# A change to a kernel

A Trainium2 kernel in raw Bass. Each change is traced through the code before it is run; then its result is given, and at the end why.

## The inputs

From the reference program:

~~~python
kernel_name = 'mk_xattn_seq_d4_seqx_r8_2d4f05'
~~~

The reference program's inputs, by name, type and shape:

~~~text
x: float32 [8, 256, 128]
ctx_768: float32 [8, 64, 96]
L0_xattn_wq1: float32 [128, 1024]
L0_xattn_wk1: float32 [128, 1024]
L0_xattn_wv1: float32 [128, 1024]
L0_xattn_wo1: float32 [1024, 128]
L0_xattn_bo1: float32 [128]
L0_xattn_wq2: float32 [128, 1024]
L0_xattn_wk2: float32 [96, 1024]
L0_xattn_wv2: float32 [96, 1024]
L0_xattn_wo2: float32 [1024, 128]
L0_xattn_bo2: float32 [128]
L0_xattn_w_ff1: float32 [128, 1024]
L0_xattn_b_ff1: float32 [1024]
L0_xattn_w_ff2: float32 [512, 128]
L0_xattn_b_ff2: float32 [128]
L0_xattn_g1: float32 [128]
L0_xattn_b1: float32 [128]
L0_xattn_g2: float32 [128]
L0_xattn_b2: float32 [128]
L0_xattn_g3: float32 [128]
L0_xattn_b3: float32 [128]
L1_xattn_Wq: float32 [128, 128]
L1_xattn_Wk: float32 [128, 96]
L1_xattn_Wv: float32 [128, 96]
L1_xattn_Wo: float32 [128, 128]
L1_xattn_bo: float32 [128]
L2_xattn_pre_w1: float32 [96, 128]
L2_xattn_pre_w2: float32 [128, 128]
L2_xattn_norm_w: float32 [4, 128]
L2_xattn_in_proj_w: float32 [4, 512, 128]
L2_xattn_conv_w: float32 [4, 256, 4]
L2_xattn_conv_b: float32 [4, 256]
L2_xattn_x_proj_w: float32 [4, 40, 256]
L2_xattn_dt_proj_w: float32 [4, 256, 8]
L2_xattn_dt_proj_b: float32 [4, 256]
L2_xattn_A_log: float32 [4, 256, 16]
L2_xattn_D_param: float32 [4, 256]
L2_xattn_out_proj_w: float32 [4, 128, 256]
L2_xattn_final_norm_w: float32 [128]
L3_xattn_ln1_g: float32 [128]
L3_xattn_ln1_b: float32 [128]
L3_xattn_ln2_g: float32 [128]
L3_xattn_ln2_b: float32 [128]
L3_xattn_ln3_g: float32 [128]
L3_xattn_ln3_b: float32 [128]
L3_xattn_Wq1: float32 [128, 1024]
L3_xattn_Wk1: float32 [128, 1024]
L3_xattn_Wv1: float32 [128, 1024]
L3_xattn_Wo1: float32 [1024, 128]
L3_xattn_bo1: float32 [128]
L3_xattn_Wq2: float32 [128, 1024]
L3_xattn_Wk2: float32 [96, 1024]
L3_xattn_Wv2: float32 [96, 1024]
L3_xattn_Wo2: float32 [1024, 128]
L3_xattn_bo2: float32 [128]
L3_xattn_Wff1: float32 [128, 1024]
L3_xattn_bff1: float32 [1024]
L3_xattn_Wff2: float32 [512, 128]
L3_xattn_bff2: float32 [128]
~~~

## The kernel

This version passes the check below. Parts that the changes do not touch are left out, as marked.

~~~python
from contextlib import ExitStack
import concourse.bass as bass
from concourse import mybir
F32 = mybir.dt.float32
F32R = mybir.dt.float32r
ALU = mybir.AluOpType
ACT = mybir.ActivationFunctionType
AX = mybir.AxisListType
P = 128
BATCH, TOKENS, DIM = 8, 256, 128
CTX, CTX_DIM = 64, 96
SEQ = CTX + TOKENS
HEADS = 16
PAIRS = HEADS // 2
FF = 512
STATES, DT_RANK, CONV = 16, 8, 4
INNER = 2
# ... lines 18 to 24 stand in the diff
W_DT, W_X_COLS = 192, 448
V_ALOG, V_CONVB, V_D, V_NORM, V_COLS = 0, 32, 34, 36, 37
DEEP = 4
SPLIT = 6
def program(nc, ins, out):
    ctx = ExitStack()
    with ctx:
        def sb(name, shape, dt=F32):
            return ctx.enter_context(nc.sbuf_tensor(name, shape, dt))
        def sem(name):
            return ctx.enter_context(nc.semaphore(name))
        resid = sb("resid", [P, BATCH, SEQ])
        mean_w = sb("mean_w", [P, P])
        ident = sb("ident", [P, P])
        sel = sb("sel", [P, 32, P], F32R)
        ctxT = sb("ctxT", [CTX_DIM, BATCH * CTX])
        small = sb("small", [P, 64])
        wk1 = sb("wk1", [P, PAIRS, P])
        bq1 = sb("bq1", [P, PAIRS, 2 * P])
        wv1 = sb("wv1", [P, 2 * BANK])
        wo1 = sb("wo1", [P, PAIRS, P])
        wk2 = sb("wk2", [P, PAIRS, CTX_DIM])
        bq2 = sb("bq2", [P, PAIRS, 2 * P])
        wv2 = sb("wv2", [P, PAIRS, CTX_DIM])
        bo2 = sb("bo2", [P, PAIRS, 2 * P])
        wf1 = sb("wf1", [P, 2 * FF])
        wf2 = sb("wf2", [P, 4, P])
        pre1 = sb("pre1", [CTX_DIM, P])
        pre2 = sb("pre2", [P, P])
        conv_w = sb("conv_w", [P, CONV, 2 * P])
        w_z = sb("w_z", [P, 2 * P])
        w_x = sb("w_x", [P, W_X_COLS])
        w_o = sb("w_o", [P, 2 * P])
# ... lines 58 to 63 stand in the diff
        vo2 = sb("vo2", [CTX_DIM, HEADS, P])
        raw_w = m1[:].rearrange("p h c -> p (h c)")[:, 0:2 * P]
        raw_taps = m1[:].rearrange("p h c -> p (h c)")[:, 2 * P:2 * P + CONV * 2 * P].rearrange("p (k c) -> p k c", k=CONV)
        arena = sb("arena", [P, ARENA])
        class Arena:
            def __init__(self):
                self.at = 0
            def take(self, cols, parts=P):
                a = arena[0:parts, self.at:self.at + cols]
                self.at += cols
                assert self.at <= ARENA, self.at
                return a
        ps = ctx.enter_context(nc.psum_tensor("ps", [P, 8, BANK], F32))
# ... lines 77 to 79 left out
        const = phase("const", "pool mean ident sel self_zero")
        SELF = ("fold_full fold_free xb kq kq0 kq1 s_full max exp rinv scaled misc_full misc_free "
                "pt_full0 pt_full1 pt_free0 pt_free1 av ot fold_done")
        CROSS = ("foldm_full foldm_a foldm_d kx_full kx_a kx_d ctxb v_full v_free xb s_full max sub exp sum rinv scaled "
                 "pt_full0 pt_full1 pt_free0 pt_free1 y_full resid")
        FFN = "g_full g_free a_full gelu ff y_full resid"
        LN = "mean cent sq var lnv rstd xhat done"
        ph = {}
        def instances(name, signals, who):
            sems = phase(name, signals)
            for k, (n, folds) in enumerate(who):
                ph[n] = dict(first=(k == 0), seqs=BATCH * k, folds=folds, **sems)
        instances("self", SELF, [("self0", 0), ("self3", PAIRS)])
        instances("cross", CROSS, [("cross0", 0), ("cross1", 16), ("cross3", 24)])
        instances("ff", FFN, [("ff0", 0), ("ff3", 0)])
        ln = phase("ln", LN)
        for k, n in enumerate(("ln01", "ln02", "ln03", "ln31", "ln32", "ln33")):
# ... lines 97 to 103 stand in the diff
               "bo1": 18, "final": 19, "bf01": 20, "bf31": 28}
        def vec(name, n=1, at=0):
            c = VEC[name] + at
            return small[:, c:c + n]
        def tokens(b, n=1):
            if n == 1:
                return resid[:, bass.ds(b, 1), CTX:SEQ].rearrange("p a t -> p (a t)")
            return resid[:, b:b + n, CTX:SEQ]
        block = ctx.enter_context(nc.Block())
        def ln_buffers():
# ... lines 114 to 116 left out
            sq = a.take(4 * BANK).rearrange("p (c t) -> p c t", t=BANK)
            return xn, cent, sq
        def ln_tensor(pe, s, before):
            xn, cent, sq = ln_buffers()
            if before:
                pe.wait_ge(*before)
            for c in range(4):
                nc.tensor.matmul(ps[:, c, :], mean_w[:], tokens(2 * c, 2), start=True, stop=True).then_inc(s["mean"], 1)
            for c in range(4):
                pe.wait_ge(s["sq"], s["k"] + c + 1)
                nc.tensor.matmul(ps[:, 4 + c, :], mean_w[:], sq[:, c, :], start=True, stop=True).then_inc(s["var"], 1)
        def ln_scalar(act, s, before=None):
            xn, cent, sq = ln_buffers()
            for c in range(4):
                act.wait_ge(s["cent"], s["k"] + c + 1)
                nc.scalar.activation(sq[:, c, :], cent[:, c, :], ACT.Square).then_inc(s["sq"], 1)
            for c in range(4):
                act.wait_ge(s["var"], s["k"] + c + 1)
                nc.scalar.activation(ps[:, c, :], ps[:, 4 + c, :], ACT.Ln, bias=EPS).then_inc(s["lnv"], 1)
                act.wait_ge(s["lnv"], s["k"] + c + 1)
                nc.scalar.activation(ps[:, c, :], ps[:, c, :], ACT.Exp, scale=-0.5).then_inc(s["rstd"], 1)
        def ln_vector(dve, s, g, b):
            xn, cent, sq = ln_buffers()
            for c in range(4):
                dve.wait_ge(s["mean"], s["k"] + c + 1)
                nc.vector.tensor_tensor(cent[:, c, :].rearrange("p (a t) -> p a t", a=2), tokens(2 * c, 2),
                                        ps[:, c, :].rearrange("p (a t) -> p a t", a=2), ALU.subtract).then_inc(s["cent"], 1)
            for c in range(4):
                dve.wait_ge(s["rstd"], s["k"] + c + 1)
                nc.vector.scalar_tensor_tensor(cent[:, c, :], cent[:, c, :], vec(g), ps[:, c, :], ALU.mult, ALU.mult).then_inc(s["xhat"], 1)
                dve.wait_ge(s["xhat"], s["k"] + c + 1)
                nc.vector.tensor_scalar(xn[:, 2 * c:2 * c + 2, :].rearrange("p a t -> p (a t)"), cent[:, c, :], vec(b), None, ALU.add).then_inc(s["done"], 1)
# ... lines 149 to 162 left out
        def fold_copy(eng, copy, par, dst, groups, parts, full, freed, past, k, scale):
            pieces, n = fold_pieces(groups)
            dst = dst[:].rearrange("p h c -> p (h c)")
            for g, c in pieces:
                at = g * (HEADS // groups * P) + c
                if k % 2 == par:
                    eng.wait_ge(full, past + k + 1)
                    copy(dst[0:parts, at:at + n], ps[0:parts, k % 4, 0:n], scale).then_inc(freed[par], 1)
                k += 1
            return k
        def act_copy(o, i, scale=1.0):
            return nc.scalar.activation(o, i, ACT.Copy, scale=scale)
        def dve_copy(o, i, scale=1.0):
            return nc.vector.tensor_scalar(o, i, scale, None, ALU.mult) if scale != 1.0 else nc.vector.tensor_copy(o, i)
# ... lines 177 to 191 left out
        def self_tensor(pe, s, lnp, weights):
# ... lines 193 to 198 left out
            with pe.Fori(0, BATCH) as b:
                nb = b + s["seqs"]
                xb, kx, v, p, pt, ot = (B[n] for n in ("xb", "kx", "v", "p", "pt", "ot"))
                x_dyn = B["xn"][:, bass.ds(b, 1), :].rearrange("p a t -> p (a t)")
# ... lines 203 to 215 left out
                def scores(st):
# ... lines 217 to 219 left out
                    for i in range(2):
                        h = 4 * q + 2 * i
                        mm = nc.tensor.matmul(ps[:, 2 * t + i, :], xb[:, t * P:(t + 1) * P], kx[:, h:h + 2, :], start=True, stop=True)
                    mm.then_inc(s["s_full"], 1)
                def transposes(st):
                    q, t = divmod(st, 2)
                    pe.wait_ge(s["scaled"], nb * STEPS + (st + 1))
                    for f, (full, freed) in enumerate(((s["pt_full0"], s["pt_free0"]), (s["pt_full1"], s["pt_free1"]))):
                        pe.wait_ge(freed, nb * STEPS + (st + 1))
                        for i in range(2):
                            for j in range(2):
                                c = (2 * i + j) * P
                                mm = nc.tensor.transpose(ps[:, 4 + f, c:c + P], p[:, t, 2 * f + i, j * P:(j + 1) * P], ident[:])
                        mm.then_inc(full, 1)
                def head_outputs(q):
# ... lines 235 to 237 left out
                    for g in range(2):
                        for j in range(2):
                            for o in range(2):
                                h = 4 * q + 2 * g + o
                                mm = nc.tensor.matmul(ps[64 * o:64 * o + 64, 6, g * TOKENS:(g + 1) * TOKENS], v[:, j, h * 64:(h + 1) * 64],
# ... lines 243 to 245 left out
                for h in range(4):
                    mm = keys(h, ps[:, h // 2, (h % 2) * TOKENS:(h % 2 + 1) * TOKENS])
                mm.then_inc(s["kq"], 1)
                pe.wait_ge(s["exp"], nb * STEPS + STEPS)
                for h in range(4):
                    mm = keys(4 + h, ps[:, 2 + h // 2, (h % 2) * TOKENS:(h % 2 + 1) * TOKENS])
# ... lines 252 to 276 left out
                for g in range(PAIRS):
                    mm = nc.tensor.matmul(ps[:, 7, 0:TOKENS], wo1[:, g, :], ot[:, g, :], start=(g == 0), stop=(g == PAIRS - 1))
                mm.then_inc(s["misc_full"], 1)
        def self_scalar(act, s, lnp):
# ... lines 281 to 284 left out
            with act.Fori(0, BATCH) as b:
# ... lines 286 to 289 left out
                def exps(st):
                    q, t = divmod(st, 2)
                    act.wait_ge(s["max"], nb * STEPS + (st + 1))
                    for i in range(4):
                        e = nc.scalar.activation(p[:, t, i, :], ps[:, 2 * t + i // 2, (i % 2) * TOKENS:(i % 2 + 1) * TOKENS], ACT.Exp,
                                                 bias=B["max"][:, t, i:i + 1], accum_out=B["sum"][:, t, i:i + 1])
# ... lines 296 to 397 left out
        def cross_tensor(pe, s, groups, before, weights):
# ... lines 399 to 412 left out
            with pe.Fori(0, BATCH) as b:
                nb = b + s["seqs"]
                xb, kx, v, p, pt, ctxb = (B[n] for n in ("xb", "kx", "v", "p", "pt", "ctxb"))
                def values(k):
                    pe.wait_ge(s["v_free"], nb * 2 + (k + 1))
                    for o in range(2):
                        mm = nc.tensor.matmul(ps[64 * o:64 * o + 64, 7, :], ctxb, vo[:, 4 * k:4 * k + 4, o, :], start=True, stop=True, skip_group_check=True)
                    mm.then_inc(s["v_full"], 1)
                def scores(t):
                    pe.wait_ge(s["sub"], nb * 2 + (t + 1))
                    for i in range(2):
                        mm = nc.tensor.matmul(ps[:, 2 * t + i, :], xb[:, t * P:(t + 1) * P], kx[:, 8 * i:8 * i + 8, bass.ds(b * CTX, CTX)], start=True, stop=True)
                    mm.then_inc(s["s_full"], 1)
                def transposes(t):
                    pe.wait_ge(s["scaled"], nb * 2 + (t + 1))
                    for f, (full, freed) in enumerate(((s["pt_full0"], s["pt_free0"]), (s["pt_full1"], s["pt_free1"]))):
                        pe.wait_ge(freed, nb * 2 + (t + 1))
                        for i in range(4):
                            g = 4 * f + i
                            mm = nc.tensor.transpose(ps[:, 4 + f, i * P:(i + 1) * P], p[:, t, 2 * g:2 * g + 2, :].rearrange("p h j -> p (h j)"), ident[:])
# ... lines 433 to 445 left out
                for g in range(PAIRS):
                    mm = nc.tensor.matmul(ps[:, 6, 0:TOKENS], v[:, g, :], pt[:, g, :], start=(g == 0), stop=(g == PAIRS - 1))
                mm.then_inc(s["y_full"], 1)
        def cross_scalar(act, s, groups, scale):
            B = cross_buffers()
            k = fold_copy(act, act_copy, 0, m2, groups, CTX_DIM, s["foldm_full"], (s["foldm_a"], s["foldm_d"]), s["folds"], 0, scale)
            fold_copy(act, act_copy, 0, vo2, groups, CTX_DIM, s["foldm_full"], (s["foldm_a"], s["foldm_d"]), s["folds"], k, 1.0)
            for h in range(0, HEADS, 2):
                act.wait_ge(s["kx_full"], 2 * s["seqs"] + h + 1)
                act_copy(B["kx"][:, h, :], ps[:, h % 4, :]).then_inc(s["kx_a"], 1)
            with act.Fori(0, BATCH) as b:
                nb = b + s["seqs"]
                p, pt = B["p"], B["pt"]
                def exps(t):
                    act.wait_ge(s["sub"], nb * 2 + (t + 3))
                    e = p[:, t, :, :].rearrange("p h j -> p (h j)")
                    nc.scalar.activation(e, e, ACT.Exp).then_inc(s["exp"], 1)
                def turn(t):
                    act.wait_ge(s["pt_full1"], nb * 2 + (t + 1))
                    act_copy(pt[:, 4:8, t * P:(t + 1) * P], ps[:, 5, :].rearrange("p (g t) -> p g t", g=4)).then_inc(s["pt_free1"], 1)
                exps(0)
                act.wait_ge(s["v_full"], nb * 2 + 1)
                act_copy(B["v"][:, 0:4, :].rearrange("p g c -> p (g c)"), ps[:, 7, :]).then_inc(s["v_free"], 1)
                exps(1)
                act.wait_ge(s["v_full"], nb * 2 + 2)
                act_copy(B["v"][:, 4:8, :].rearrange("p g c -> p (g c)"), ps[:, 7, :]).then_inc(s["v_free"], 1)
                turn(0)
                turn(1)
        def cross_vector(dve, s, groups, scale, bias):
            B = cross_buffers()
            k = fold_copy(dve, dve_copy, 1, m2, groups, CTX_DIM, s["foldm_full"], (s["foldm_a"], s["foldm_d"]), s["folds"], 0, scale)
            fold_copy(dve, dve_copy, 1, vo2, groups, CTX_DIM, s["foldm_full"], (s["foldm_a"], s["foldm_d"]), s["folds"], k, 1.0)
            for h in range(1, HEADS, 2):
                dve.wait_ge(s["kx_full"], 2 * s["seqs"] + h + 1)
                dve_copy(B["kx"][:, h, :], ps[:, h % 4, :]).then_inc(s["kx_d"], 1)
            for c, n in ((s["v_free"], 1), (s["sub"], 2), (s["pt_free0"], 1), (s["pt_free1"], 1), (s["resid"], 1)) if s["first"] else ():
                dve.sem_inc(c, n)
            with dve.Fori(0, BATCH) as b:
# ... lines 484 to 486 left out
                def shift(t):
# ... lines 488 to 491 left out
                    nc.vector.tensor_tensor(p[:, t, :, :], sc, mx[:, t, :].unsqueeze(2).to_broadcast([P, HEADS, CTX]), ALU.subtract).then_inc(s["sub"], 1)
                def inverse(t):
                    dve.wait_ge(s["exp"], nb * 2 + (t + 1))
                    nc.vector.tensor_reduce(sm[:, t, :], p[:, t, :, :], AX.X, ALU.add).then_inc(s["sum"], 1)
                    dve.wait_ge(s["sum"], nb * 2 + (t + 1))
                    nc.vector.reciprocal(ri[:, t, :], sm[:, t, :]).then_inc(s["rinv"], 1)
                def turn(t):
                    dve.wait_ge(s["pt_full0"], nb * 2 + (t + 1))
                    dve_copy(pt[:, 0:4, t * P:(t + 1) * P], ps[:, 4, :].rearrange("p (g t) -> p g t", g=4)).then_inc(s["pt_free0"], 1)
# ... lines 501 to 507 left out
                nc.vector.scalar_tensor_tensor(tokens(b), ps[:, 6, 0:TOKENS], vec(bias), tokens(b), ALU.add, ALU.add).then_inc(s["resid"], 1)
        def xn_source(b):
            return cross_buffers()["xn"][:, bass.ds(b, 1), :].rearrange("p a t -> p (a t)")
        def cross_pool(pool, s, source, ready):
# ... lines 512 to 515 left out
            with pool.Fori(0, BATCH) as b:
                nb = b + s["seqs"]
                nc.gpsimd.tensor_copy(xb, source(b)).then_inc(s["xb"], 1)
                nc.gpsimd.tensor_copy(ctxb, ctxT[:, bass.ds(b * CTX, CTX)]).then_inc(s["ctxb"], 1)
                for t in range(2):
                    pool.wait_ge(s["rinv"], nb * 2 + (t + 1))
                    nc.gpsimd.tensor_tensor(p[:, t, :, :], p[:, t, :, :], B["rinv"][:, t, :].unsqueeze(2).to_broadcast([P, HEADS, CTX]),
                                            ALU.mult).then_inc(s["scaled"], 1)
# ... lines 524 to 530 left out
        def ff_tensor(pe, s, lnp, weights):
# ... lines 532 to 534 left out
            with pe.Fori(0, BATCH) as b:
                nb = b + s["seqs"]
                x_dyn = xn[:, bass.ds(b, 1), :].rearrange("p a t -> p (a t)")
# ... lines 538 to 544 left out
                pe.wait_ge(s["resid"], nb + 1)
                for m in range(4):
                    pe.wait_ge(s["ff"], nb * 4 + (m + 5))
                    mm = nc.tensor.matmul(ps[:, 6, 0:TOKENS], wf2[:, m, :], prod[:, m, :], start=(m == 0), stop=(m == 3))
                mm.then_inc(s["y_full"], 1)
        def ff_scalar(act, s, lnp, bias):
            xn, gel, prod = ff_buffers()
            act.wait_ge(*lnp["ready"])
            if s["first"]:
                act.sem_inc(s["gelu"], 4)
            with act.Fori(0, BATCH) as b:
                nb = b + s["seqs"]
                for m in range(4):
                    act.wait_ge(s["g_full"], nb * 4 + (m + 1))
                    act.wait_ge(s["ff"], nb * 4 + (m + 1))
                    nc.scalar.activation(gel[:, m, :], ps[:, m, 0:TOKENS], ACT.Gelu, bias=vec(bias, 1, 4 + m)).then_inc(s["gelu"], 1)
        def ff_vector(dve, s, bias, out_bias):
            xn, gel, prod = ff_buffers()
            if s["first"]:
                dve.sem_inc(s["ff"], 4)
            if s["first"]:
                dve.sem_inc(s["resid"], 1)
            with dve.Fori(0, BATCH) as b:
                nb = b + s["seqs"]
                for m in range(4):
                    dve.wait_ge(s["gelu"], nb * 4 + (m + 5))
                    dve.wait_ge(s["a_full"], nb * 4 + (2 * (m // 2) + 2))
                    nc.vector.scalar_tensor_tensor(prod[:, m, :], ps[:, 4 + m // 2, (m % 2) * TOKENS:(m % 2 + 1) * TOKENS], vec(bias, 1, m), gel[:, m, :],
                                                   ALU.add, ALU.mult).then_inc(s["ff"], 1)
                dve.wait_ge(s["y_full"], nb + 1)
                nc.vector.scalar_tensor_tensor(tokens(b), ps[:, 6, 0:TOKENS], vec(out_bias), tokens(b), ALU.add, ALU.add).then_inc(s["resid"], 1)
        def mamba_buffers():
            a = Arena()
# ... lines 578 to 584 stand in the diff
            for n in ("da", "h", "hc"):
                two(n, DEEP)
            B["csb"] = a.take(DEEP * SEQ).rearrange("p (s t) -> p s t", s=DEEP)
            for n in ("sq", "rs", "x96"):
                B[n] = a.take(SEQ)
            B["hn"] = a.take(CONV - 1 + SEQ)
            B["pe"] = whole(B["h"], 0)[:, 0:BATCH * CTX]
            B["pl"] = whole(B["h"], 1)[:, 0:BATCH * CTX]
            return B
        def whole(t, k=0):
            return t[:, k, :, :].rearrange("p i t -> p (i t)")
# ... lines 596 to 605 stand in the diff
            return resid[:, bass.ds(b, 1), :].rearrange("p a t -> p (a t)")
        def mamba_loop(eng, front, states, new_layer=None):
            for n in range(STATES):
                front(n, 0, 0, 0)
            states(0, SPLIT, 0, 0, 0, None, (1, 0, 1))
            def turn(l, b, last):
                k = b if isinstance(b, int) else 0
                g = l * BATCH + b
                def unit(j):
                    if isinstance(b, int) and k + j >= BATCH:
# ... lines 616 to 618 left out
            def run(l, b, par, last):
                g, one, two = turn(l, b, last)
                if new_layer is not None and one is not None and isinstance(b, int) and b == BATCH - 2 and not last:
                    new_layer(l + 1)
                states(SPLIT, STATES, g, l, par, None, one)
# ... lines 624 to 634 left out
                layer(l, False)
            layer(LAYERS - 1, True)
        def mamba_tensor(pe):
            B = mamba_buffers()
            pe.wait_ge(ld["pre"], 32)
            pe.wait_ge(*PREV)
            nc.tensor.matmul(ps[:, 6, :], pre1[:], ctxT[:], start=True, stop=True).then_inc(s["pre_full"], 1)
            pe.wait_ge(s["pre_t"], 1)
            nc.tensor.matmul(ps[:, 7, :], pre2[:], B["pe"], start=True, stop=True).then_inc(s["pre_full"], 1)
# ... lines 644 to 682 stand in the diff
            def reduce(n, g):
                if n == 0:
                    pe.wait_ge(s["y0"], g * 2 + 2)
                pe.wait_ge(s["hc"], g * STATES + (n + DEEP + 1))
                for i in range(2):
                    mm = nc.tensor.matmul(ps_y[:, i, :], ident[:], B["hc"][:, n % DEEP, i, :], start=(n == 0), stop=(n == STATES - 1), skip_group_check=True)
                mm.then_inc(s["yfull"], 1)
            def back(n, g, l, more):
                if n < 2:
                    reduce(STATES - 2 + n, g)
                if n == 4:
                    pe.wait_ge(s["w_o"], l * 16 + 16)
                    pe.wait_ge(s["yg"], g + 1)
                    if more:
                        pe.wait_ge(s["cev"], (g + 1) * STATES + (n + 2))
                    for i in range(2):
                        mm = nc.tensor.matmul(ps_c, w_o[:, i * P:(i + 1) * P], B["y"][:, 0, i, :], start=(i == 0), stop=(i == 1))
                    mm.then_inc(s["o_full"], 1)
                if n == 5 and more:
                    pe.wait_ge(s["resid"], g + (BATCH + 1))
            def states(lo, hi, g, l, p, before, ahead):
                for n in range(lo, hi):
                    if g is not None:
# ... lines 706 to 708 left out
                        if n + 1 < STATES:
# ... lines 710 to 712 left out
                    if g is not None:
                        if n >= 2:
                            reduce(n - 2, g)
                        for m in () if n == 4 and before is not None else (5, 6) if n == 5 and before is not None else (n + 1,) if n + 1 < STATES else ():
# ... lines 717 to 720 left out
        def mamba_scalar(act):
            B = mamba_buffers()
            act.wait_ge(s["pre_full"], 1)
            nc.scalar.activation(B["pe"], ps[:, 6, :], ACT.Exp, scale=-1.0).then_inc(s["pre_e"], 1)
            act.wait_ge(ld["mvec"], 16)
            nc.scalar.activation(nega[:], mvec[:].rearrange("p (l c) -> p l c", c=V_COLS)[:, :, V_ALOG:V_ALOG + 2 * STATES], ACT.Exp).then_inc(s["nega0"], 1)
            act.wait_ge(s["pre_l"], 1)
            nc.scalar.activation(B["pl"], B["pe"], ACT.Ln).then_inc(s["pre_s"], 1)
            act.wait_ge(s["pre_s"], 1)
            nc.scalar.activation(B["pl"], B["pl"], ACT.Exp, scale=-1.0).then_inc(s["pre_s"], 1)
            act.wait_ge(s["nega"], 1)
            def front(n, g, l, p):
# ... lines 733 to 779 stand in the diff
                    if ahead is not None:
                        front(n, ahead[0], ahead[1], (p + 1) % 2)
            mamba_loop(act, front, states)
        def mamba_vector(dve):
            B = mamba_buffers()
            dve.wait_ge(s["pre_e"], 1)
            nc.vector.tensor_scalar(B["pe"], B["pe"], 1e19, 1.0, ALU.min, ALU.add).then_inc(s["pre_l"], 1)
            dve.wait_ge(s["nega0"], 1)
            nc.vector.tensor_scalar(nega[:], nega[:], -1.0, None, ALU.mult).then_inc(s["nega"], 1)
            dve.wait_ge(s["pre_s"], 2)
            nc.vector.tensor_tensor(B["pe"], ps[:, 6, :], B["pl"], ALU.mult).then_inc(s["pre_t"], 1)
            dve.wait_ge(s["pre_full"], 2)
            nc.vector.memset(B["hn"][:, 0:CONV - 1], 0.0).then_inc(s["pre_done"], 1)
            nc.vector.memset(B["x96"][96:P, :], 1.0).then_inc(s["pre_done"], 1)
# ... lines 794 to 839 stand in the diff
                    for i in range(2):
                        nc.vector.scalar_tensor_tensor(B["y"][:, 0, i, :], B["xi"][:, p, i, :], layer_vector(l, V_D + i), ps_y[:, i, :], ALU.mult, ALU.add)\
                            .then_inc(s["y0"], 1)
                if n == 5:
                    dve.wait_ge(s["o_full"], g + 1)
                    nc.vector.tensor_tensor(slot_of(slot), slot_of(slot), ps_c, ALU.add).then_inc(s["resid"], 1)
            def states(lo, hi, g, l, p, before, ahead):
                for n in range(lo, hi):
                    if before is not None:
                        back(n, before[0], before[1], (p + 1) % 2, before[2])
                    if g is not None:
                        if n == 0:
# ... lines 852 to 860 stand in the diff
                    if ahead is not None:
                        front(n, ahead[0], ahead[1], (p + 1) % 2, ahead[2])
            mamba_loop(dve, lambda n, g, l, p: front(n, g, l, p, 0), states)
        def mamba_pool(pool):
# ... lines 865 to 872 stand in the diff
            def front(n, g, l, p, slot):
# ... lines 874 to 888 stand in the diff
            def back(n, g, p):
                if n == 3:
                    pool.wait_ge(s["y0"], g * 2 + 4)
                    pool.wait_ge(s["zs"], g + 1)
                    nc.gpsimd.tensor_tensor(whole(B["y"]), whole(B["y"]), whole(B["zs"], p), ALU.mult).then_inc(s["yg"], 1)
            def states(lo, hi, g, l, p, before, ahead):
                for n in range(lo, hi):
                    if before is not None:
                        back(n, before[0], (p + 1) % 2)
                    if g is not None:
                        pool.wait_ge(s["h"], g * STATES + (n + DEEP + 1))
                        pool.wait_ge(s["cev"], g * STATES + (n + 2))
                        pool.wait_ge(s["yfull"], g * STATES + (n + 1))
                        nc.gpsimd.tensor_tensor(B["hc"][:, n % DEEP], B["h"][:, n % DEEP], B["csb"][:, n % DEEP:n % DEEP + 1, :].to_broadcast([P, 2, SEQ]),
# ... lines 903 to 909 stand in the diff
        def final_tensor(pe):
            sq = arena[:, 0:4 * BANK].rearrange("p (c t) -> p c t", t=BANK)
            for c in range(4):
                pe.wait_ge(fin["sq"], c + 1)
                nc.tensor.matmul(ps[:, c, :], mean_w[:], sq[:, c, :], start=True, stop=True).then_inc(fin["ms"], 1)
        def final_scalar(act):
            sq = arena[:, 0:4 * BANK].rearrange("p (c t) -> p c t", t=BANK)
            act.wait_ge(*DONE)
            for c in range(4):
                nc.scalar.activation(sq[:, c, :].rearrange("p (a t) -> p a t", a=2), tokens(2 * c, 2), ACT.Square).then_inc(fin["sq"], 1)
            for c in range(4):
                act.wait_ge(fin["ms"], c + 1)
                nc.scalar.activation(ps[:, 4 + c, :], ps[:, c, :], ACT.Ln, bias=EPS).then_inc(fin["lnv"], 1)
                act.wait_ge(fin["lnv"], c + 1)
                nc.scalar.activation(ps[:, 4 + c, :], ps[:, 4 + c, :], ACT.Exp, scale=-0.5).then_inc(fin["rs"], 1)
        def final_vector(dve):
            for c in range(4):
                dve.wait_ge(fin["rs"], c + 1)
                nc.vector.scalar_tensor_tensor(tokens(2 * c, 2), tokens(2 * c, 2), vec("final"), ps[:, 4 + c, :].rearrange("p (a t) -> p a t", a=2),
                                               ALU.mult, ALU.mult).then_inc(fin["xn"], 1)
# ... lines 930 to 933 left out
        def resid_done(s):
            return s["resid"], s["seqs"] + BATCH + 1
        @block.sync
        def _(sp):
            sp.dma_start(resid[:, :, CTX:SEQ], ins["x"]).then_inc(ld["x"], 16)
            sp.dma_start(small[:, 0:36], ins["vectors"]).then_inc(ld["small"], 16)
            for dst, n in ((wk1, "wk1_0"), (bq1, "bq1_0"), (wv1, "wv1_0"), (wo1, "wo1_0")):
                sp.dma_start(dst[:], ins[n]).then_inc(ld["self0"], 16)
            sp.dma_start(ctxT[:], ins["ctx"]).then_inc(ld["cross0"], 16)
            for dst, n in ((wk2, "wk2_0"), (bq2, "bq2_0"), (wv2, "wv2_0"), (bo2, "bo2_0")):
                sp.dma_start(dst[:], ins[n]).then_inc(ld["cross0"], 16)
            for dst, n in ((wf1, "wf1_0"), (wf2, "wf2_0")):
                sp.dma_start(dst[:], ins[n]).then_inc(ld["ff0"], 16)
            for dst, n in ((pre1, "pre1"), (pre2, "pre2")):
                sp.dma_start(dst[:], ins[n]).then_inc(ld["pre"], 16)
            sp.wait_ge(*self_done(self0))
            for dst, n in ((wk1, "wk1_3"), (bq1, "bq1_3"), (wv1, "wv1_3"), (wo1, "wo1_3")):
                sp.dma_start(dst[:], ins[n]).then_inc(ld["self3"], 16)
            sp.wait_ge(cross0["foldm_full"], 2 * PAIRS)
            for dst, n in ((wk2, "wk2_1"), (wv2, "wv2_1")):
                sp.dma_start(dst[:].rearrange("p g c -> p (g c)")[:, 0:CTX_DIM], ins[n]).then_inc(ld["cross1"], 16)
            for dst, n in ((bq2, "bq2_1"), (bo2, "bo2_1")):
                sp.dma_start(dst[:], ins[n]).then_inc(ld["cross1"], 16)
            sp.wait_ge(*resid_done(ff0))
            for dst, n in ((wf1, "wf1_3"), (wf2, "wf2_3")):
                sp.dma_start(dst[:], ins[n]).then_inc(ld["ff3"], 16)
            sp.wait_ge(cross1["foldm_full"], 24)
            for dst, n in ((wk2, "wk2_3"), (bq2, "bq2_3"), (wv2, "wv2_3"), (bo2, "bo2_3")):
                sp.dma_start(dst[:], ins[n]).then_inc(ld["cross3"], 16)
            sp.dma_start(mvec[:], ins["mvec"]).then_inc(ld["mvec"], 16)
            def raw_weights(l):
                sp.dma_start(raw_w, ins["mraw"][bass.ds(l, 1), :, :].rearrange("a p c -> p (a c)")).then_inc(mb["raw"], 16)
                sp.dma_start(raw_taps.rearrange("p k c -> p (k c)"), ins["mtaps"][bass.ds(l, 1), :].rearrange("a c -> (a c)").partition_broadcast(P)).then_inc(mb["raw"], 16)
            def layer_weights(dst, n, l, signal):
                sp.dma_start(dst[:], ins[n][bass.ds(l, 1), :, :].rearrange("a p c -> p (a c)")).then_inc(signal, 16)
            raw_weights(0)
            layer_weights(w_z, "mz", 0, mb["w_z"])
            layer_weights(w_x, "mx", 0, mb["w_x"])
            layer_weights(w_o, "mo", 0, mb["w_o"])
            with sp.Fori(1, LAYERS) as l:
                sp.wait_ge(mb["fold"], l)
# ... lines 975 to 981 stand in the diff
            with sp.Fori(0, BATCH) as b:
                sp.wait_ge(ff3["resid"], b + (BATCH + 2))
                sp.dma_start(out[:, bass.ds(b, 1), :], resid[:, bass.ds(b, 1), CTX:SEQ]).then_inc(ld["out"], 16)
            sp.wait_ge(ld["out"], BATCH * 16)
        @block.gpsimd
        def _(pool):
            nc.gpsimd.memset(mean_w[:], 1.0 / DIM).then_inc(const["mean"], 1)
            nc.gpsimd.memset(ident[:], 0.0).then_inc(const["pool"], 1)
            pool.wait_ge(const["pool"], 1)
# ... lines 991 to 1024 left out
        def _(dve):
# ... lines 1026 to 1028 left out
            dve_copy(sel[:], arena[:, SEL_AT:SEL_AT + 32 * P].rearrange("p (n c) -> p n c", c=P)).then_inc(const["sel"], 1)
# ... lines 1030 to 1045 left out
        def _(pe):
# ... lines 1047 to 1055 left out
            pe.wait_ge(const["sel"], 1)
# ... lines 1057 to 1144 left out
~~~

## The check

Each version is built for the chip and then run in the instruction-level simulator with its race detector on. The run must end, and the outputs must be finite and agree with the reference within bounds. A version can fail by a data race, a semaphore race, a deadlock, NaN or inf, wrong values, a read of memory that it has not written, or a refusal by the build. The simulator fills memory that was never written with NaN and refuses most reads of bytes that still belong to an earlier tile.

## Change 1, to the kernel above

~~~diff
--- before.py
+++ after.py
@@ -18,7 +18,7 @@
 LAYERS = 4
 EPS = 1e-5
 BANK = 512
-ARENA = 19203
+ARENA = 19203 + 640
 SEL_AT = 12288
 QUADS = HEADS // 4
 STEPS = 2 * QUADS
@@ -58,6 +58,7 @@
         mvec = sb("mvec", [P, LAYERS * V_COLS])
         nega = sb("nega", [P, LAYERS * 2 * STATES])
         nega_cur = sb("nega_cur", [P, 2, 2 * STATES])
+        conv_b = sb("conv_b", [P, 2, 2])
         x2 = sb("x2", [P, 2, SEQ], F32R)
         m1 = sb("m1", [P, HEADS, P])
         m2 = sb("m2", [CTX_DIM, HEADS, P])
@@ -97,7 +98,7 @@
             ph[n] = dict(k=4 * k, ready=(ln["done"], 4 * k + 4), **ln)
         mb = phase("mamba", "pre_full pre_e pre_l pre_s pre_t pre_done raw w_z w_x w_o fold nega0 nega "
                             "sq ms lnv rs hn conv cv xe xc xl xs xi z_full z ze zc zl zg zs xd_full x96 hi x2 "
-                            "zdt_full a_cur abs e l c q s1 s2 s3 dt u bfull cfull da cev dbu h hc yfull y0 yg o_full resid")
+                            "zdt_full a_cur b_cur abs relu er e l c q s1 s2 dt u bfull cfull da cev dbu h hc yfull y0 yg o_full resid")
         fin = phase("fin", "sq ms lnv rs xn")
         VEC = {"g01": 0, "b01": 1, "g02": 2, "b02": 3, "g03": 4, "b03": 5, "bo01": 6, "bo02": 7, "bf02": 8,
                "g31": 9, "b31": 10, "g32": 11, "b32": 12, "g33": 13, "b33": 14, "bo31": 15, "bo32": 16, "bf32": 17,
@@ -578,7 +579,7 @@
             B = {}
             def two(name, sets=1):
                 B[name] = a.take(sets * 2 * SEQ).rearrange("p (s i t) -> p s i t", s=sets, i=2)
-            for n in ("ex", "ez", "cv", "c", "a", "y"):
+            for n in ("ex", "ez", "cv", "c", "a", "r", "y"):
                 two(n)
             for n in ("xi", "zs", "dt", "u"):
                 two(n, 2)
@@ -596,10 +597,10 @@
         s = mb
         PREV = (ph["cross1"]["resid"], 2 * BATCH + 1)
         ps_dbu = ps[:, 0:2, :].rearrange("p k c -> p (k c)")[:, 0:2 * SEQ]
-        ps_b = ps[:, 2, 0:SEQ]
+        ps_b = (ps[:, 2, 0:SEQ], ps[:, 7, 0:SEQ])
         ps_c = ps[:, 3, 0:SEQ]
         ps_y = ps[:, 4:6, 0:SEQ]
-        ps_front = ps[:, 6:8, 0:SEQ]
+        ps_front = ps[:, 6, 0:SEQ]
         def layer_vector(l, c, n=1):
             return mvec[:, bass.ds(l * V_COLS + c, n)]
         def slot_of(b):
@@ -644,39 +645,45 @@
             def front(n, g, l, p):
                 if n == 0:
                     pe.wait_ge(s["sq"], g + 1)
-                    nc.tensor.matmul(ps_front[:, 0, :], mean_w[:], B["sq"], start=True, stop=True).then_inc(s["ms"], 1)
+                    nc.tensor.matmul(ps_front, mean_w[:], B["sq"], start=True, stop=True).then_inc(s["ms"], 1)
                 if 2 <= n < 6:
                     i, k = divmod(2 * (n - 2), CONV)
                     if n == 2:
                         pe.wait_ge(s["hn"], g + 1)
                         pe.wait_ge(s["fold"], l + 1)
+                    if n == 4:
+                        pe.wait_ge(s["cv"], g * 2 + 1)
                     for k in (k, k + 1):
-                        mm = nc.tensor.matmul(ps_front[:, i, :], conv_w[:, k, i * P:(i + 1) * P], B["hn"][:, k:k + SEQ], start=(k == 0), stop=(k == CONV - 1))
+                        mm = nc.tensor.matmul(ps_front, conv_w[:, k, i * P:(i + 1) * P], B["hn"][:, k:k + SEQ], start=(k == 0), stop=(k == CONV - 1))
                     if k == CONV - 1:
                         mm.then_inc(s["conv"], 1)
                 if n in (6, 7):
                     i = n - 6
                     if i == 0:
                         pe.wait_ge(s["w_z"], l * 16 + 16)
-                    pe.wait_ge(s["cv"], g * 2 + i + 1)
-                    nc.tensor.matmul(ps_front[:, i, :], w_z[:, i * P:(i + 1) * P], B["hn"][:, CONV - 1:], start=True, stop=True).then_inc(s["z_full"], 1)
-                if n == 9:
+                        pe.wait_ge(s["cv"], g * 2 + 2)
+                    else:
+                        pe.wait_ge(s["z"], g * 2 + 1)
+                    nc.tensor.matmul(ps_front, w_z[:, i * P:(i + 1) * P], B["hn"][:, CONV - 1:], start=True, stop=True).then_inc(s["z_full"], 1)
+                if n == 8:
                     pe.wait_ge(s["w_x"], l * 16 + 16)
-                    pe.wait_ge(s["z"], g + 1)
+                    pe.wait_ge(s["z"], g * 2 + 2)
                     pe.wait_ge(s["xi"], g + 1)
                     for i in range(2):
-                        mm = nc.tensor.matmul(ps_front[0:96, 0, :], w_x[:, 96 * i:96 * (i + 1)], B["xi"][:, p, i, :], start=(i == 0), stop=(i == 1))
+                        mm = nc.tensor.matmul(ps_front[0:96, :], w_x[:, 96 * i:96 * (i + 1)], B["xi"][:, p, i, :], start=(i == 0), stop=(i == 1))
                     mm.then_inc(s["xd_full"], 1)
-                if n == 10:
-                    pe.wait_ge(s["x96"], g + 1)
-                    for i in range(2):
-                        mm = nc.tensor.matmul(ps_front[:, i, :], w_x[:, W_DT + i * P:W_DT + (i + 1) * P], B["x96"], start=True, stop=True)
-                    mm.then_inc(s["zdt_full"], 1)
+                if n in (9, 10):
+                    i = n - 9
+                    if i == 0:
+                        pe.wait_ge(s["x96"], g + 1)
+                    else:
+                        pe.wait_ge(s["relu"], g * 2 + 1)
+                    nc.tensor.matmul(ps_front, w_x[:, W_DT + i * P:W_DT + (i + 1) * P], B["x96"], start=True, stop=True).then_inc(s["zdt_full"], 1)
             def broadcast_b(n, g, p):
                 if n == 0:
                     pe.wait_ge(s["x2"], g + 1)
                 pe.wait_ge(s["dbu"], g * STATES + (n + 1))
-                nc.tensor.matmul(ps_b, sel[0:96, n, :], x2[0:96, p, :], start=True, stop=True).then_inc(s["bfull"], 1)
+                nc.tensor.matmul(ps_b[n % 2], sel[0:96, n, :], x2[0:96, p, :], start=True, stop=True).then_inc(s["bfull"], 1)
             def broadcast_c(n, g, p):
                 pe.wait_ge(s["cev"], g * STATES + (n + 1))
                 nc.tensor.matmul(ps_c, sel[0:96, STATES + n, :], x2[0:96, p, :], start=True, stop=True).then_inc(s["cfull"], 1)
@@ -733,47 +740,60 @@
                 ex, ez, a = (whole(B[x]) for x in ("ex", "ez", "a"))
                 if n == 1:
                     act.wait_ge(s["ms"], g + 1)
-                    nc.scalar.activation(B["rs"], ps_front[:, 0, :], ACT.Ln, bias=EPS).then_inc(s["lnv"], 1)
+                    nc.scalar.activation(B["rs"], ps_front, ACT.Ln, bias=EPS).then_inc(s["lnv"], 1)
                     act.wait_ge(s["lnv"], g + 1)
                     nc.scalar.activation(B["rs"], B["rs"], ACT.Exp, scale=-0.5).then_inc(s["rs"], 1)
-                if n == 6:
+                if n in (3, 5):
+                    i = (n - 3) // 2
+                    act.wait_ge(s["conv"], g * 2 + (i + 1))
+                    nc.scalar.activation(B["cv"][:, 0, i, :], ps_front, ACT.Identity, bias=conv_b[:, p, i:i + 1]).then_inc(s["cv"], 1)
+                if n == 5:
                     act.wait_ge(s["cv"], g * 2 + 2)
                     nc.scalar.activation(ex, whole(B["cv"]), ACT.Exp, scale=-1.0).then_inc(s["xe"], 1)
-                if n == 7:
+                if n == 6:
                     act.wait_ge(s["xc"], g + 1)
                     nc.scalar.activation(ex, ex, ACT.Ln).then_inc(s["xl"], 1)
                     act.wait_ge(s["xl"], g + 1)
                     nc.scalar.activation(ex, ex, ACT.Exp, scale=-1.0).then_inc(s["xs"], 1)
-                if n == 9:
-                    act.wait_ge(s["z"], g + 1)
+                if n in (6, 7):
+                    i = n - 6
+                    act.wait_ge(s["z_full"], g * 2 + (i + 1))
+                    act_copy(B["zs"][:, p, i, :], ps_front).then_inc(s["z"], 1)
+                if n == 8:
+                    act.wait_ge(s["z"], g * 2 + 2)
                     nc.scalar.activation(ez, whole(B["zs"], p), ACT.Exp, scale=-1.0).then_inc(s["ze"], 1)
                     act.wait_ge(s["xd_full"], g + 1)
-                    act_copy(B["x96"][0:96, :], ps_front[0:96, 0, :]).then_inc(s["x96"], 1)
+                    act_copy(B["x96"][0:96, :], ps_front[0:96, :]).then_inc(s["x96"], 1)
+                if n in (9, 10):
+                    i = n - 9
+                    act.wait_ge(s["zdt_full"], g * 2 + (i + 1))
+                    nc.scalar.activation(B["a"][:, 0, i, :], ps_front, ACT.Abs).then_inc(s["abs"], 1)
+                    nc.scalar.activation(B["r"][:, 0, i, :], ps_front, ACT.Relu).then_inc(s["relu"], 1)
+                if n == 11:
+                    act.wait_ge(s["abs"], g * 2 + 2)
+                    nc.scalar.activation(ex, a, ACT.Exp, scale=-1.0).then_inc(s["e"], 1)
+                    act.wait_ge(s["e"], g + 1)
+                    nc.scalar.activation(a, ex, ACT.Ln, bias=1.0).then_inc(s["l"], 1)
+                    nc.scalar.activation(whole(B["cv"]), ex, ACT.Square, scale=0.5 ** 0.5).then_inc(s["q"], 1)
                 if n == 13:
                     act.wait_ge(s["zc"], g + 1)
                     nc.scalar.activation(ez, ez, ACT.Ln).then_inc(s["zl"], 1)
                 if n == 14:
                     act.wait_ge(s["zl"], g + 1)
                     nc.scalar.activation(ez, ez, ACT.Exp, scale=-1.0).then_inc(s["zg"], 1)
-                if n == 11:
-                    act.wait_ge(s["zdt_full"], g + 1)
-                    nc.scalar.activation(B["a"][:, 0], ps_front, ACT.Abs).then_inc(s["abs"], 1)
-                    act.wait_ge(s["abs"], g + 1)
-                    nc.scalar.activation(ex, a, ACT.Exp, scale=-1.0).then_inc(s["e"], 1)
-                if n == 12:
-                    act.wait_ge(s["e"], g + 1)
-                    nc.scalar.activation(a, ex, ACT.Ln, bias=1.0).then_inc(s["l"], 1)
+            def decay(n, g, p):
+                if n == 0:
+                    act.wait_ge(s["a_cur"], g + 1)
+                    act.wait_ge(s["dt"], g + 1)
+                act.wait_ge(s["h"], g * STATES + (n + 1))
+                for i in range(2):
+                    e = nc.scalar.activation(B["da"][:, n % DEEP, i, 1:SEQ], B["dt"][:, p, i, 1:SEQ], ACT.Exp, scale=nega_cur[:, p, i * STATES + n:i * STATES + n + 1])
+                e.then_inc(s["da"], 1)
             def states(lo, hi, g, l, p, before, ahead):
                 for n in range(lo, hi):
                     if g is not None:
-                        if n == 0:
-                            act.wait_ge(s["a_cur"], g + 1)
-                            act.wait_ge(s["dt"], g + 1)
-                        act.wait_ge(s["h"], g * STATES + (n + 1))
-                        for i in range(2):
-                            e = nc.scalar.activation(B["da"][:, n % DEEP, i, 1:SEQ], B["dt"][:, p, i, 1:SEQ], ACT.Exp,
-                                                     scale=nega_cur[:, p, i * STATES + n:i * STATES + n + 1])
-                        e.then_inc(s["da"], 1)
+                        for m in (0, 1) if n == 0 else (n + 1,) if n + 1 < STATES else ():
+                            decay(m, g, p)
                         act.wait_ge(s["cfull"], g * STATES + (n + 1))
                         act.wait_ge(s["hc"], g * STATES + (n + 1))
                         act_copy(B["csb"][:, n % DEEP, :], ps_c).then_inc(s["cev"], 1)
@@ -794,46 +814,45 @@
             nc.vector.memset(B["da"][:, :, :, 0:1], 0.0).then_inc(s["pre_done"], 1)
             dve_copy(resid[:, :, 0:CTX], ps[:, 7, :].rearrange("p (b j) -> p b j", j=CTX)).then_inc(s["pre_done"], 1)
             dve.wait_ge(s["pre_done"], 4)
-            for c, n in ((s["resid"], BATCH), (s["dbu"], 1), (s["h"], DEEP), (s["y0"], 2)):
+            for c, n in ((s["resid"], BATCH), (s["dbu"], 2), (s["h"], DEEP), (s["y0"], 2)):
                 dve.sem_inc(c, n)
             def front(n, g, l, p, slot):
                 ex, ez, a, c, cv = (whole(B[x]) for x in ("ex", "ez", "a", "c", "cv"))
                 if n == 1:
                     dve.wait_ge(s["rs"], g + 1)
                     nc.vector.scalar_tensor_tensor(B["hn"][:, CONV - 1:], slot_of(slot), layer_vector(l, V_NORM), B["rs"], ALU.mult, ALU.mult).then_inc(s["hn"], 1)
-                if n in (4, 6):
-                    i = (n - 4) // 2
-                    dve.wait_ge(s["conv"], g * 2 + (i + 1))
-                    nc.vector.tensor_scalar(B["cv"][:, 0, i, :], ps_front[:, i, :], layer_vector(l, V_CONVB + i), None, ALU.add).then_inc(s["cv"], 1)
-                if n == 7:
+                    dve_copy(conv_b[:, p, :], layer_vector(l, V_CONVB, 2)).then_inc(s["b_cur"], 1)
+                if n == 6:
                     dve.wait_ge(s["xe"], g + 1)
                     nc.vector.tensor_scalar(ex, ex, 1e19, 1.0, ALU.min, ALU.add).then_inc(s["xc"], 1)
-                if n == 8:
-                    dve.wait_ge(s["z_full"], g * 2 + 2)
-                    dve_copy(B["zs"][:, p], ps_front).then_inc(s["z"], 1)
-                if n == 10:
+                if n == 7:
+                    dve.wait_ge(s["xs"], g + 1)
+                    nc.vector.tensor_tensor(whole(B["xi"], p), cv, ex, ALU.mult).then_inc(s["xi"], 1)
+                if n == 9:
                     dve.wait_ge(s["x96"], g + 1)
                     dve_copy(x2[0:96, p, :], B["x96"][0:96, :]).then_inc(s["hi"], 1)
                     dve.wait_ge(s["hi"], g + 1)
                     nc.vector.tensor_tensor(x2[32:64, p, :], B["x96"][32:64, :], x2[32:64, p, :], ALU.subtract).then_inc(s["x2"], 1)
-                if n == 11:
+                if n == 10:
                     dve.wait_ge(s["ze"], g + 1)
                     nc.vector.tensor_scalar(ez, ez, 1e19, 1.0, ALU.min, ALU.add).then_inc(s["zc"], 1)
                 if n == 12:
+                    dve_copy(nega_cur[:, p, :], nega[:, bass.ds(l * 2 * STATES, 2 * STATES)]).then_inc(s["a_cur"], 1)
                     dve.wait_ge(s["e"], g + 1)
                     nc.vector.tensor_scalar(c, ex, 1.0, -1.0, ALU.add, ALU.add).then_inc(s["c"], 1)
-                    nc.vector.scalar_tensor_tensor(cv, ex, -0.5, ex, ALU.mult, ALU.mult).then_inc(s["q"], 1)
-                if n == 13:
                     dve.wait_ge(s["l"], g + 1)
                     dve.wait_ge(s["c"], g + 1)
-                    nc.vector.tensor_tensor(c, a, c, ALU.subtract).then_inc(s["s1"], 1)
+                    nc.vector.tensor_tensor(c, c, a, ALU.subtract).then_inc(s["s1"], 1)
+                if n == 13:
                     dve.wait_ge(s["q"], g + 1)
                     dve.wait_ge(s["s1"], g + 1)
-                    nc.vector.scalar_tensor_tensor(c, c, 0.0, cv, ALU.min, ALU.max).then_inc(s["s2"], 1)
-                    dve_copy(nega_cur[:, p, :], nega[:, bass.ds(l * 2 * STATES, 2 * STATES)]).then_inc(s["a_cur"], 1)
+                    nc.vector.scalar_tensor_tensor(c, c, 0.0, cv, ALU.max, ALU.min).then_inc(s["s2"], 1)
+                    dve.wait_ge(s["er"], g + 1)
+                    dve.wait_ge(s["s2"], g + 1)
+                    nc.vector.tensor_tensor(whole(B["dt"], p), whole(B["r"]), c, ALU.subtract).then_inc(s["dt"], 1)
                 if n == 14:
-                    dve.wait_ge(s["s3"], g + 1)
-                    nc.vector.scalar_tensor_tensor(B["dt"][:, p], ps_front, 0.0, B["c"][:, 0], ALU.max, ALU.add).then_inc(s["dt"], 1)
+                    dve.wait_ge(s["dt"], g + 1)
+                    nc.vector.tensor_tensor(whole(B["u"], p), whole(B["dt"], p), whole(B["xi"], p), ALU.mult).then_inc(s["u"], 1)
             def back(n, g, l, p, slot):
                 if n == 3:
                     dve.wait_ge(s["yfull"], g * STATES + (STATES + DEEP))
@@ -852,9 +871,9 @@
                             dve.wait_ge(s["u"], g + 1)
                         dve.wait_ge(s["bfull"], g * STATES + (n + 1))
                         dve.wait_ge(s["h"], g * STATES + (n + DEEP))
-                        nc.vector.tensor_tensor(ps_dbu.rearrange("p (i t) -> p i t", i=2), B["u"][:, p], ps_b.unsqueeze(1).to_broadcast([P, 2, SEQ]),
+                        nc.vector.tensor_tensor(ps_dbu.rearrange("p (i t) -> p i t", i=2), B["u"][:, p], ps_b[n % 2].unsqueeze(1).to_broadcast([P, 2, SEQ]),
                                                 ALU.mult).then_inc(s["dbu"], 1)
-                        dve.wait_ge(s["dbu"], g * STATES + (n + 2))
+                        dve.wait_ge(s["dbu"], g * STATES + (n + 3))
                         dve.wait_ge(s["da"], g * STATES + (n + 1))
                         dve.wait_ge(s["hc"], g * STATES + (n + 1))
                         nc.vector.tensor_tensor_scan(whole(B["h"], n % DEEP), whole(B["da"], n % DEEP), ps_dbu, 0.0, ALU.mult, ALU.add).then_inc(s["h"], 1)
@@ -865,8 +884,8 @@
             B = mamba_buffers()
             for c, n in ((s["hc"], DEEP), (s["yfull"], DEEP), (s["cev"], 1)):
                 pool.sem_inc(c, n)
-            def fold(l):
-                if not isinstance(l, int):
+            def fold(l, first=False):
+                if not first:
                     pool.wait_ge(s["conv"], l * 2 * BATCH)
                 pool.wait_ge(s["raw"], l * 32 + 32)
                 nc.gpsimd.tensor_tensor(conv_w[:], raw_taps, raw_w.unsqueeze(1).to_broadcast([P, CONV, 2 * P]), ALU.mult).then_inc(s["fold"], 1)
@@ -874,15 +893,10 @@
                 if n == 0:
                     pool.wait_ge(s["resid"], g + 1)
                     nc.gpsimd.tensor_tensor(B["sq"], slot_of(slot), slot_of(slot), ALU.mult).then_inc(s["sq"], 1)
-                if n == 8:
-                    pool.wait_ge(s["xs"], g + 1)
-                    nc.gpsimd.tensor_tensor(whole(B["xi"], p), whole(B["cv"]), whole(B["ex"]), ALU.mult).then_inc(s["xi"], 1)
-                if n == 13:
-                    pool.wait_ge(s["s2"], g + 1)
-                    nc.gpsimd.tensor_tensor(whole(B["c"]), whole(B["c"]), whole(B["ex"]), ALU.add).then_inc(s["s3"], 1)
-                if n == 14:
-                    pool.wait_ge(s["dt"], g + 1)
-                    nc.gpsimd.tensor_tensor(whole(B["u"], p), whole(B["dt"], p), whole(B["xi"], p), ALU.mult).then_inc(s["u"], 1)
+                if n == 11:
+                    pool.wait_ge(s["relu"], g * 2 + 2)
+                    pool.wait_ge(s["e"], g + 1)
+                    nc.gpsimd.tensor_tensor(whole(B["r"]), whole(B["r"]), whole(B["ex"]), ALU.add).then_inc(s["er"], 1)
                 if n == 15:
                     pool.wait_ge(s["zg"], g + 1)
                     nc.gpsimd.tensor_tensor(whole(B["zs"], p), whole(B["zs"], p), whole(B["ez"]), ALU.mult).then_inc(s["zs"], 1)
@@ -903,7 +917,7 @@
                                                 ALU.mult).then_inc(s["hc"], 1)
                     if ahead is not None:
                         front(n, ahead[0], ahead[1], (p + 1) % 2, ahead[2])
-            fold(0)
+            fold(0, first=True)
             pool.wait_ge(s["pre_done"], 4)
             mamba_loop(pool, lambda n, g, l, p: front(n, g, l, p, 0), states, fold)
         DONE = (mb["resid"], (LAYERS + 1) * BATCH)
@@ -975,7 +989,7 @@
                 raw_weights(l)
                 sp.wait_ge(mb["z_full"], l * 2 * BATCH)
                 layer_weights(w_z, "mz", l, mb["w_z"])
-                sp.wait_ge(mb["zdt_full"], l * BATCH)
+                sp.wait_ge(mb["zdt_full"], l * 2 * BATCH)
                 layer_weights(w_x, "mx", l, mb["w_x"])
                 sp.wait_ge(mb["o_full"], l * BATCH)
                 layer_weights(w_o, "mo", l, mb["w_o"])
~~~

### Trace

1. Hunks, in the diff's order.
 - `ARENA` grows by 640 columns.
 - `conv_b` [P, 2, 2] is a new SBUF tensor.
 - The semaphores gain `b_cur`, `relu` and `er`, and lose `s3`.
 - Arena buffer `r` is added.
 - `ps_b` becomes a pair (banks 2 and 7), and `ps_front` shrinks to bank 6.
 - PE `front`: conv, z, xd and zdt all go through bank 6, with new waits on `cv`, `z` and `relu`.
 - ACT `front`: takes over the conv bias, z copy, `Abs`, `Relu` and `Square`. `decay` runs one state ahead.
 - DVE: `dbu` is seeded with 2. `front` writes `conv_b`, and `xi`, `dt` and `u` move to it.
 - Pool: loses `xi`, `s3` and `u`, and gains `er`. `fold` takes a flag.
 - SP: the `zdt_full` threshold doubles.

2. Space. The seven single buffers take 7*640 = 4480 columns. The four double ones take 5120, `da`/`h`/`hc` 7680, `csb` 1280, three rows 960 and `hn` 323. The sum is 19843 = 19203 + 640, so the assert holds exactly. All listed SBUF tensors come to about 48987 columns, or 195948 bytes. The Trainium skill gives about 208 KiB usable, 212992 bytes. It fits.

3. Pair `ps_b`. `broadcast_b` waits `dbu` >= 16g+n+1. With the seed of 2, this needs multiplies up to state n-2 done, which is the previous reader of that bank. For n = 0, 1 at g = 0 the wait passes on the seed. For n = 8 it needs value 9, which is seven real increments (states 0 to 6), and state 6 used bank 2 just before state 8 does. For n = 15 it needs 16, states 0 to 13. The scan's wait of `n + 3` is 2 seeds plus n+1 increments, its own multiply. Bank 7 last held the `pre2` product. DVE seeds `dbu` after `pre_done` >= 4, which includes the copy out of bank 7. The pair is ordered.

4. Does one-bank `ps_front` block or collide? First trip, g = 0: the mean goes into bank 6, and ACT reads it at n = 1 (`lnv`, then `rs`). DVE waits `rs`, writes `hn`, and PE waits `hn` before the taps, so that read is over. The half-1 taps at n = 4 wait `cv` >= 1, from ACT at n = 3. z half 0 waits `cv` >= 2, and half 1 waits `z` >= 1. xd waits `z` >= 2. zdt half 0 waits `x96`, which follows the ACT read of xd. Half 1 waits `relu` >= 1. Each wait names the last reader. `Abs` precedes `Relu` on ACT, whose queue is strict FIFO.

5. Is there a cycle in the front? ACT at n = 6 waits `xc`, given by DVE at n = 6 after `xe`, which ACT gave at n = 5. PE at n = 8 waits `xi`, from DVE at n = 7 after `xs`. ACT at n = 8 waits `xd_full`, which needs these, ACT's own `z` copies at n = 6 and 7, and the `w_x` load. DVE at n = 12 waits `e` and `l` from ACT at n = 11. At n = 13 it waits `er`, which Pool gives at n = 11 after `relu` >= 2 and `e`. No cycle appears.

6. `decay` run ahead. At n = 0 it handles states 0 and 1, at n = 7 state 8, at n = 14 state 15, at n = 15 none. It waits `h` >= 16g+m+1. With the seed of 4 that means scan m-4 is done, the last reader of slot m % 4. For m = 0 to 3 at g = 0 the seed satisfies it. `a_cur` and `dt` are waited at m = 0. DVE issues `a_cur` at n = 12 and `dt` at n = 13 of the front. Ordered.

7. softplus algebra. c = e - l, where l = ln(1+e). Then max(c, 0) and min with e²/2, as the `Square` with scale sqrt(0.5) supplies. dt = relu + e - c, which is relu + l. This is the negated form of the earlier lines, so values agree. `Square` overwrites `cv`, whose last reader is `xi` on DVE. PE waited `xi` before xd, and ACT's `zdt_full` wait comes after it, so the overwrite is ordered.

8. New name `conv_b`: who writes it before the first read? DVE, front n == 1, issues in this order: `scalar_tensor_tensor(B["hn"]...).then_inc(s["hn"], 1)`, then `dve_copy(conv_b[:, p, :], layer_vector(l, V_CONVB, 2)).then_inc(s["b_cur"], 1)`. ACT at n == 3 does `act.wait_ge(s["conv"], g * 2 + (i + 1))`, then the `Identity` with `bias=conv_b[:, p, i:i + 1]`. Does any wait cover the copy? `b_cur` is a name introduced by this diff, so only lines of the diff can wait on it, and none does. It appears only in the phase string and in that `then_inc`.

9. Could another chain order it? In the prologue, g = 0: `conv` reaches 1 from PE, which waited `hn` >= 1 and `fold` >= 1. `hn` is raised by the instruction before the copy, so it covers nothing after itself. `fold` comes from Pool with `first=True`, waiting only `raw`. ACT's earlier waits in the front are `ms` and `lnv`. DVE's next front increment after the copy is at n = 6 (`xc`), and it needs `xe`, which ACT gives at n = 5, after both biased activations. No edge runs from the copy to the read.

10. Does the main loop hide it? For the ahead front, DVE's copy at n = 1 follows scan 1, and the next DVE increments are `dbu` and `h` of state 2. ACT at n = 3 first waits `h` for `decay(4)`, satisfied by scan 0, and `cfull`/`hc` belonging to states at or below 3. Even if some such chain covers later turns, the prologue has `states` not running at all, so its first trip is uncovered.

11. What would the values be? The copy covers two columns on DVE, while PE still runs four tap matmuls of 320 columns before `conv` is raised. In time the bias is probably already in place, so NaN from unwritten `conv_b` is unlikely. The detector judges ordering, and the Trainium skill says engines synchronise only through semaphores.

12. Remaining places. `Relu` output `r` is read by Pool after `relu` >= 2. The `u` product waits `dt`, and its `xi` operand is an earlier DVE write followed by many waits. SP's `zdt_full` at l*16 matches two increments per turn times 8.

13. Forecast: bank 6, the `ps_b` pair and the softplus rewrite hold. The `conv_b` write on DVE and its read as the ACT bias in the prologue have no ordering on any schedule, since `b_cur` is raised and never waited for. A data race should be reported there first, ahead of any wrong value.

Verdict before the run: it fails with a data race (chance of passing: 4 in 100).

### Result

The version failed with a data race.

~~~text
RaceCondition: Single-core race (core 0)
READ(conv_b) without proper synchronization with prior op WRITE(conv_b) which is DVE instruction #566, but this READ is only synchronized with DVE instructions through #565.
Prior Instruction I-3947 : DVE TensorCopy out=[dt.float32@conv_b_set:[[4, 128], [1, 2]]] in=[dt.float32@mvec_set+32:[[148, 128], [1, 2]]]  update:S[mamba_b_cur]++1
Current Instruction I-1771 : ACT Activation wait:S[mamba_conv]>=1 out=[dt.float32@arena_set+1280:[[19843, 128], [1, 320]]] in=[dt.float32@ps_set+3072:[[4096, 128], [1, 320]], dt.float32@conv_b_set:[[4, 128], [1, 1]], 1, 0] func=ActivationFunctionType.Identity  update:S[mamba_cv]++1
~~~

## Trying a fix

Steps 8 and 9 found it: DVE #566 (I-3947) writes `conv_b` and raises `b_cur`, while ACT's `Identity` I-1771 waits only `mamba_conv` >= 1, which covers DVE through #565. The repair tried here supplies ACT's wait for `b_cur` at `g + 1`.

~~~diff
--- before.py
+++ after.py
@@ -747,4 +747,5 @@
                     i = (n - 3) // 2
                     act.wait_ge(s["conv"], g * 2 + (i + 1))
+                    act.wait_ge(s["b_cur"], g + 1)
                     nc.scalar.activation(B["cv"][:, 0, i, :], ps_front, ACT.Identity, bias=conv_b[:, p, i:i + 1]).then_inc(s["cv"], 1)
                 if n == 5:
~~~

One copy per turn makes `g + 1` the exact count, and DVE issues it at n = 1 without needing ACT's n = 3, so no cycle arises. The next copy follows `rs` of the next turn, which ACT gives after the biased reads, so reuse and the uncounted increment are ordered. The risk left is a second fault hidden behind the first, likely in the lines not printed; the moved products and bank 6 look covered by the existing waits. Chance of passing: 87 in 100.

The patched version passed the check.

The patched version passed, which confirms that the check finds no race or deadlock once ACT waits for `b_cur`; it was not run on a chip. The wait cures the fault: it names the copy's own increment, one per turn. It gives up no part of the change. The repeat at `n == 5` waits for a count already reached at `n == 3` and adds no order. Issuing the copy before the `hn` instruction would, by the code, let the chain through `hn` and `conv` cover it too; that was not run.

## Why change 1 failed

The deciding rule comes from the code and the message: a semaphore orders its waiter after the incrementing instruction, not after a later one on that queue. The kernel before the change had no `conv_b`: DVE took the bias straight from `mvec` in its own `tensor_scalar`.

The Trainium skill's overview calls unsynchronised access by two engines a real hazard. If the copy came late on a chip, the activation would read a bias that is stale or was never written; whether that happens was not run.

The trace in hindsight. Steps 8 and 9 decided it and hold: they set the order of the `hn` and `conv_b` instructions, searched for a wait on `b_cur`, and showed that `hn` "covers nothing after itself". Step 1 misstates two owners: `Abs` was already on ACT and `dt` was already written by DVE before the change, so neither moved; the verdict does not rest on this. Recounted: the arena's 19843 columns, the seeds of 2 and 4, and 16 `zdt_full` increments per layer hold. Step 10, on later turns, leans on left-out loop lines, and step 11's "probably already in place" is a guess about timing that the run does not test. The patched version's pass fits steps 3 to 7 and 12 for the simulator: bank 6, the `ps_b` pair, the `decay` lead and the softplus rewrite raise no fault there.

To carry over. When a change adds a copy that another engine reads, find the wait or chain of waits that orders the read after the copy: it must start from the copy's own increment, or from one that is sent only once the copy is complete, such as that of a later compute instruction or a drain on the same in-order queue. A chain that starts only from the instruction issued just before the copy does not cover it.
